# A change to a kernel

A Trainium2 kernel in Tile for eight cores. Each change is traced through the code before it is run; then its result is given, and at the end why.

## The inputs

From the reference program:

~~~python
kernel_name = 'mk_seq_preln_d1_jaxref_r8_5037b3'
~~~

The reference program's inputs, by name, type and shape, before any split over the cores:

~~~text
L0_attn_x: bfloat16 [8, 512, 128]
L0_attn_norm_w: bfloat16 [128]
L0_attn_Wq: bfloat16 [128, 128]
L0_attn_Wk: bfloat16 [128, 128]
L0_attn_Wv: bfloat16 [128, 128]
L0_attn_Wqf: bfloat16 [8, 16]
L0_attn_Wkf: bfloat16 [8, 16]
L0_attn_Wout: bfloat16 [256, 128]
L0_ffn_gate_W: bfloat16 [128, 8]
L0_ffn_mlp_W1: bfloat16 [4, 128, 512]
L0_ffn_mlp_b1: bfloat16 [4, 512]
L0_ffn_mlp_W2: bfloat16 [4, 512, 128]
L0_ffn_mlp_b2: bfloat16 [4, 128]
L0_ffn_kan_ln_g0: bfloat16 [4, 128]
L0_ffn_kan_ln_b0: bfloat16 [4, 128]
L0_ffn_kan_sl_W0: bfloat16 [4, 1024, 256]
L0_ffn_kan_sl_b0: bfloat16 [4, 256]
L0_ffn_kan_ln_g1: bfloat16 [4, 256]
L0_ffn_kan_ln_b1: bfloat16 [4, 256]
L0_ffn_kan_sl_W1: bfloat16 [4, 2048, 128]
L0_ffn_kan_sl_b1: bfloat16 [4, 128]
~~~

## The kernel

This version passes the check below.

~~~python
from contextlib import ExitStack, nullcontext
import numpy as np
from concourse import mybir
from concourse.bass import MemoryType
BF = mybir.dt.bfloat16
F32 = mybir.dt.float32
U32 = mybir.dt.uint32
ALU = mybir.AluOpType
AF = mybir.ActivationFunctionType
AX = mybir.AxisListType
CAP = 96
GRID = [-1.2 + 0.2 * i for i in range(8)]
NEG = -30000.0
SC = 1.0 / (8.0 ** 0.5)
def input_shard_spec():
    return {"L0_attn_x": (("core_a", "core_b", "hbm"), None, None)}
def tables():
    p = np.arange(128)[:, None]
    f = np.arange(128)[None, :]
    t = np.arange(64)[None, :]
    ms = np.where((p >= t) & (p <= t + 64), 0.0, NEG)
    pt = p % 64
    mt = np.where((f >= pt) & (f <= pt + 64), 0.0, NEG)
    mt0 = np.where(f < 64, NEG, mt)
    r8 = np.where((p < 8) & (f % 8 == p), 1.0, 0.0)
    sec = (p % 32) // 8
    cst = np.concatenate([(p % 32 == 0) * 1.0, (sec == 2) * -1.0, (p % 32 == 0) * 1.0 - (sec == 3)], axis=1)
    parts = [
        ("ident", np.eye(128)),
        ("tri", (p < f) * 1.0),
        ("caus", (p <= f) * 1.0),
        ("ms", ms),
        ("mt", mt),
        ("mt0", mt0),
        ("bdm", (p // 8 == f // 8) * 0.5),
        ("r8", r8),
        ("iot", np.broadcast_to(np.arange(1, CAP + 1)[None, :], (128, CAP))),
        ("ioe", np.broadcast_to(np.arange(8)[None, :], (128, 8))),
        ("cst", cst),
    ]
    off, n = {}, 0
    for k, a in parts:
        off[k] = (n, n + a.shape[1])
        n += a.shape[1]
    return np.concatenate([np.asarray(a, np.float32) for _, a in parts], axis=1), off
def kernel(tc, ins, outs, dump=None):
    nc = tc.nc
    out = outs[0]
    V, S, G, T, SY = nc.vector, nc.scalar, nc.gpsimd, nc.tensor, nc.sync
    if dump is None:
        dump = lambda n, t: None
    with ExitStack() as es:
        cp = es.enter_context(tc.tile_pool(name="const", bufs=1))
        wp = es.enter_context(tc.tile_pool(name="work", bufs=3))
        bp = es.enter_context(tc.tile_pool(name="big", bufs=1))
        pst = es.enter_context(tc.tile_pool(name="ps_s", bufs=4, space=MemoryType.PSUM))
        psm = es.enter_context(tc.tile_pool(name="ps_m", bufs=1, space=MemoryType.PSUM))
        psf = es.enter_context(tc.tile_pool(name="ps_f", bufs=2, space=MemoryType.PSUM))
        psy = es.enter_context(tc.tile_pool(name="ps_y", bufs=1, space=MemoryType.PSUM))
        def score_bank(shape=(128, 512), dt=F32, name="sb"):
            return pst.tile(list(shape), dt, name=name, tag="s")
        def misc_bank(shape=(128, 512), dt=F32, name="mb"):
            return psm.tile(list(shape), dt, name=name, tag="m")
        def ffn_bank(shape=(128, 512), dt=F32, name="fb"):
            return psf.tile(list(shape), dt, name=name, tag="f")
        tab, off = tables()
        table = nc.inline_tensor(tab.astype(mybir.dt.np(BF)), name="tables")
        x_sb = cp.tile([128, 4, 128], BF, name="x_sb")
        xin = ins["L0_attn_x"][0].rearrange("(c p) d -> p c d", p=128)
        cb = cp.tile([128, tab.shape[1]], BF, name="cb")
        wqkv = cp.tile([128, 3, 128], BF, name="wqkv")
        wqf = cp.tile([8, 2, 16], BF, name="wqf")
        rows = cp.tile([8, 128], BF, name="rows")
        nrow = cp.tile([1, 128], BF, name="nrow")
        SY.dma_start(out=x_sb[:, 0, :], in_=xin[:, 0, :])
        S.dma_start(out=x_sb[:, 1, :], in_=xin[:, 1, :])
        SY.dma_start(out=x_sb[:, 2, :], in_=xin[:, 2, :])
        S.dma_start(out=x_sb[:, 3, :], in_=xin[:, 3, :])
        S.dma_start(out=nrow[:], in_=ins["L0_attn_norm_w"][None, :])
        SY.dma_start(out=cb[:], in_=table[:])
        S.dma_start(out=wqkv[:, 0, :], in_=ins["L0_attn_Wq"][:, :])
        SY.dma_start(out=wqkv[:, 1, :], in_=ins["L0_attn_Wk"][:, :])
        SY.dma_start(out=wqf[:, 0, :], in_=ins["L0_attn_Wqf"][:, :])
        S.dma_start(out=wqf[:, 1, :], in_=ins["L0_attn_Wkf"][:, :])
        SY.dma_start(out=wqkv[:, 2, :], in_=ins["L0_attn_Wv"][:, :])
        SY.dma_start(out=rows[0:4, :], in_=ins["L0_ffn_kan_ln_g0"][:, :])
        SY.dma_start(out=rows[4:8, :], in_=ins["L0_ffn_kan_ln_b0"][:, :])
        wout = cp.tile([128, 2, 128], BF, name="wout")
        SY.dma_start(out=wout[:], in_=ins["L0_attn_Wout"].rearrange("(k p) d -> p k d", p=128))
        gate = cp.tile([128, 8], BF, name="gate")
        SY.dma_start(out=gate[:], in_=ins["L0_ffn_gate_W"][:, :])
        def tb(name):
            return cb[:, off[name][0]:off[name][1]]
        ident, tri, caus, iot = tb("ident"), tb("tri"), tb("caus"), tb("iot")
        mS, mT, mT0 = tb("ms"), tb("mt"), tb("mt0")
        MT = mybir.EngineType
        first = es.enter_context(ExitStack())
        first.enter_context(tc.manual_schedule(engines={MT.Pool, MT.DVE, MT.PE, MT.Activation}))
        onesb = cp.tile([128, 128], BF, name="onesb")
        zer = cp.tile([128, 288], BF, name="zer")
        V.memset(zer[:], 0.0)
        V.memset(onesb[:], 1.0)
        mhalf = cp.tile([128, 8], F32, name="mhalf")
        V.memset(mhalf[:], -0.5)
        epsz = cp.tile([128, 2, 16], F32, name="epsz")
        V.memset(epsz[:, 0, :], 1e-6)
        V.memset(epsz[:, 1, :], 0.0)
        gbt = cp.tile([128, 8], F32, name="gbt")
        for i in range(8):
            V.memset(gbt[:, i:i + 1], -0.5 * GRID[i])
        wq_e = cp.tile([128, 16, 4, 8], BF, name="wq_e")
        wl_e = cp.tile([128, 16, 4, 8], BF, name="wl_e")
        wk_e = cp.tile([128, 16, 4, 8], BF, name="wk_e")
        V.memset(wk_e[:, :, 0, :], 0.0)
        V.memset(wq_e[:, :, 0, :], 0.0)
        V.memset(wl_e[:], 0.0)
        va = cp.tile([128, 4, 16, 9], BF, name="va")
        vw = cp.tile([128, 4, 16, 9], BF, name="vw")
        V.memset(va[:, :, :, 8:9], 1.0)
        V.memset(vw[:, :, :, 8:9], 1.0)
        V.memset(vw[0:64, 0, :, 8:9], 0.0)
        hT = cp.tile([128, 64 + 512], BF, name="hT")
        hTl = cp.tile([128, 64 + 512], BF, name="hTl")
        V.memset(hT[:, 0:64], 0.0)
        V.memset(hTl[:, 0:64], 0.0)
        kx = cp.tile([128, 4, 64 + 512], BF, name="kx")
        V.memset(kx[:, :, 0:64], 0.0)
        qlb = cp.tile([128, 2, 4, 4, 128], BF, name="qlb")
        qmb = cp.tile([128, 2, 4, 4, 128], BF, name="qmb")
        qab = cp.tile([128, 2, 4, 2, 2, 2, 64], BF, name="qab")
        mex = cp.tile([128, 2, 4, 2, 4, 32], BF, name="mex")
        def zero(eng, t):
            n = len(t.shape)
            names = " ".join("abcdefg"[:n - 1])
            v = t.rearrange("p %s -> p (%s)" % (names, names)).bitcast(F32)
            if eng is S:
                S.copy(v.rearrange("p (a b) -> p a b", b=128), zer[:, 0:256].bitcast(F32)[:, None, :].broadcast_to([128, v.shape[1] // 128, 128]))
            else:
                eng.memset(v, 0.0)
        st = cp.tile([128, 4, 6], F32, name="st")
        mv = cp.tile([128, 4, 2], F32, name="mv")
        hv = cp.tile([128, 4], F32, name="hv")
        hs = cp.tile([128, 4], F32, name="hs")
        ve = cp.tile([128, 4], F32, name="ve")
        s1 = cp.tile([128, 4], F32, name="s1")
        h_sb = cp.tile([128, 4, 128], F32, name="h_sb")
        res = cp.tile([128, 4, 128], F32, name="res")
        idf = cp.tile([128, 128], F32, name="idf")
        gatef = cp.tile([128, 8], F32, name="gatef")
        cst = cp.tile([128, 3], F32, name="cst")
        ioe = cp.tile([128, 8], F32, name="ioe")
        colp = cp.tile([128, 9], F32, name="colp")
        zero(G, mex[:])
        zero(G, qab[:, 0])
        def warm(n):
            ps = psy.tile([128, 288], F32, name="ps_warm", tag="y")
            for _ in range(n):
                T.matmul(ps[:], lhsT=zer[:, 0:128], rhs=zer[:], start=True, stop=True, skip_group_check=True)
        warm(16)
        for a in (0, 2):
            for c in (a, a + 1):
                V.bn_stats(st[:, c, :], x_sb[:, c, :])
                V.bn_aggr(mv[:, c, :], st[:, c, :])
            V.tensor_scalar(hv[:, a:a + 2], mv[:, a:a + 2, 1], 1.0 + 1e-6, 1e-11, ALU.mult, ALU.add)
            G.tensor_tensor(hs[:, a:a + 2], hv[:, a:a + 2], mhalf[:, 0:2], ALU.pow)
        V.tensor_single_scalar(ve[:], mv[:, :, 1], 1e-5, ALU.add)
        G.tensor_tensor(s1[:], ve[:], mhalf[:, 0:4], ALU.pow)
        for t in (qlb[:, 0], qmb[:, 0], qab[:, 1], qlb[:, 1], qmb[:, 1]):
            zero(G, t)
        V.tensor_copy(idf[:], ident)
        V.tensor_copy(cst[:], tb("cst"))
        V.tensor_copy(ioe[:], tb("ioe"))
        onesrow, coq, cok = cst[:, 0:1], cst[:, 1:2], cst[:, 2:3]
        w0 = cp.tile([128, 4, 8, 256], BF, name="w0")
        w0in = ins["L0_ffn_kan_sl_W0"].rearrange("e (p g) f -> p e g f", g=8)
        for e in range(4):
            SY.dma_start(out=w0[:, e], in_=w0in[:, e])
        sb0 = cp.tile([128, 4, 256], BF, name="sb0")
        g1bc = cp.tile([128, 4, 256], BF, name="g1bc")
        SY.dma_start(out=g1bc[:], in_=ins["L0_ffn_kan_ln_g1"][None, :, :].broadcast_to([128, 4, 256]))
        b1r = cp.tile([8, 128], BF, name="b1r")
        for t in range(2):
            SY.dma_start(out=b1r[4 * t:4 * t + 4], in_=ins["L0_ffn_kan_ln_b1"][:, 128 * t:128 * t + 128])
        b1c = cp.tile([128, 2, 4], F32, name="b1c")
        w1 = cp.tile([128, 4, 2, 8, 128], BF, name="w1")
        w1in = ins["L0_ffn_kan_sl_W1"].rearrange("e (t p g) o -> p e t g o", t=2, g=8)
        for e in range(4):
            SY.dma_start(out=w1[:, e], in_=w1in[:, e])
        sb1 = cp.tile([128, 4, 128], BF, name="sb1")
        mw1 = cp.tile([128, 4, 512], BF, name="mw1")
        SY.dma_start(out=mw1[:], in_=ins["L0_ffn_mlp_W1"].rearrange("e k f -> k e f"))
        mb1 = cp.tile([128, 4, 512], BF, name="mb1")
        mw2 = cp.tile([128, 4, 4, 128], BF, name="mw2")
        SY.dma_start(out=mw2[:], in_=ins["L0_ffn_mlp_W2"].rearrange("e (p t) o -> p e t o", t=4))
        mb2 = cp.tile([128, 4, 128], BF, name="mb2")
        ps = misc_bank((128, 2), BF, "ps_nw")
        T.transpose(ps[:, 0:1], nrow[:], ident[0:1, 0:1])
        V.tensor_copy(colp[:, 8:9], ps[:, 0:1])
        g0c, b0c = colp[:, 0:4], colp[:, 4:8]
        nw = colp[:, 8:9]
        ps = score_bank((128, 128), BF, "ps_wqT")
        T.transpose(ps[:], wqkv[:, 0, :], ident)
        wqT = cp.tile([128, 128], BF, name="wqT")
        psw = ps
        ps12 = score_bank((16, 256), F32, "ps_t12")
        r8 = cb[0:8, off["r8"][0]:off["r8"][1]]
        T.matmul(ps12[:, 0:128], lhsT=wqf[:, 0, :], rhs=r8, start=True, stop=True)
        T.matmul(ps12[:, 128:256], lhsT=wqf[:, 1, :], rhs=r8, start=True, stop=True)
        warm(2)
        t12 = cp.tile([16, 256], BF, name="t12")
        bd = cp.tile([128, 128], BF, name="bd")
        def wexp(w, i):
            V.tensor_copy(w[:, :, 1:4, :], wqkv[:, i, :].rearrange("p (h d) -> p h d", d=8)[:, :, None, :].broadcast_to([128, 16, 3, 8]))
        def h_cast(c):
            V.tensor_scalar(h_sb[:, c, :], x_sb[:, c, :], mv[:, c, 0:1], hs[:, c:c + 1], ALU.subtract, ALU.mult)
        def h_transpose(c):
            ps = ffn_bank((128, 128), F32, "ps_hT")
            T.transpose(ps[:], h_sb[:, c, :], idf[:])
            hsl = slice(64 + 128 * c, 192 + 128 * c)
            S.activation(hT[:, hsl], ps[:], AF.Copy, scale=nw)
            V.scalar_tensor_tensor(hTl[:, hsl], ps[:], nw, hT[:, hsl], ALU.mult, ALU.subtract)
        h_cast(0)
        h_cast(1)
        wexp(wk_e, 1)
        wexp(wq_e, 0)
        h_transpose(0)
        h_transpose(1)
        S.copy(t12[:], ps12[:])
        S.copy(wqT[:], psw[:])
        warm(4)
        ps = misc_bank((128, 128), F32, "ps_bd")
        T.matmul(ps[:], lhsT=t12[:, 0:128], rhs=t12[:, 128:256], start=True, stop=True)
        V.tensor_mul(bd[:], ps[:], tb("bdm"))
        def lin_weights():
            ps = misc_bank((128, 128), F32, "ps_wl")
            T.matmul(ps[:], lhsT=wqT[:], rhs=bd[:], start=True, stop=True)
            V.tensor_copy(wl_e[:, :, 1, :], ps[:].rearrange("p (h d) -> p h d", d=8))
            ps = ffn_bank((128, 8), BF, "ps_rows")
            T.transpose(ps[:], rows[:], ident[0:8, 0:8])
            V.tensor_copy(colp[:, 0:8], ps[:])
        qx = cp.tile([128, 4, 512], BF, name="qx")
        ql = cp.tile([128, 4, 512], BF, name="ql")
        def wcols(w, j):
            return w[:, 4 * j:4 * j + 4].rearrange("p a b c -> p (a b c)")
        def qk(a):
            ts_, hs_ = slice(256 * a, 256 * a + 256), slice(64 + 256 * a, 320 + 256 * a)
            for j in range(4):
                ps = score_bank((128, 2, 256), name="ps_qk")
                for i, w in enumerate((wk_e, wq_e)):
                    T.matmul(ps[:, i, :], lhsT=wcols(w, j), rhs=hT[:, hs_], start=(i == 0), stop=False, skip_group_check=True)
                    T.matmul(ps[:, i, :], lhsT=wcols(w, j), rhs=hTl[:, hs_], start=False, stop=True, skip_group_check=True)
                hi = wp.tile([128, 2, 256], BF, name="hi", tag="a", bufs=13)
                S.activation(hi[:], ps[:], AF.Identity, bias=onesrow)
                if True:
                    V.scalar_tensor_tensor(kx[:, j, hs_], hi[:, 0, :], cok, ps[:, 0, :], ALU.mult, ALU.add)
                    V.scalar_tensor_tensor(qx[:, j, ts_], hi[:, 1, :], coq, ps[:, 1, :], ALU.mult, ALU.add)
                if a == 0 and j == 0:
                    lin_weights()
                if a == 0 and j == 3:
                    h_cast(2)
                    h_cast(3)
                yield
            for j in (0, 2):
                ps = score_bank((128, 2, 256), name="ps_ql")
                for i in range(2):
                    T.matmul(ps[:, i, :], lhsT=wcols(wl_e, j + i), rhs=hT[:, hs_], start=True, stop=True)
                S.activation(ql[:, j:j + 2, ts_], ps[:], AF.Identity, bias=onesrow)
                yield
        def vproj(c):
            ps = misc_bank((128, 2, 128), F32, "ps_v")
            for b in range(2):
                hsl = slice(64 + 128 * c - 64 * b, 192 + 128 * c - 64 * b)
                T.matmul(ps[:, b, :], lhsT=hT[:, hsl], rhs=wqkv[:, 2, :], start=True, stop=False)
                T.matmul(ps[:, b, :], lhsT=hTl[:, hsl], rhs=wqkv[:, 2, :], start=False, stop=True)
            V.tensor_copy(va[:, c, :, 0:8], ps[:, 0, :].rearrange("p (h d) -> p h d", d=8))
            S.copy(vw[:, c, :, 0:8], ps[:, 1, :].rearrange("p (h d) -> p h d", d=8))
        x1 = cp.tile([128, 4, 128], F32, name="x1")
        x2f = cp.tile([128, 4, 128], F32, name="x2f")
        x1p = cp.tile([128, 2, 2, 128], F32, name="x1p")
        x2b = cp.tile([128, 4, 128], BF, name="x2b")
        xk = cp.tile([128, 4, 128], BF, name="xk")
        lg = cp.tile([128, 4, 8], F32, name="lg")
        tp = cp.tile([128, 4, 8], F32, name="tp")
        ix = cp.tile([128, 4, 8], U32, name="ix")
        st2 = cp.tile([128, 4, 6], F32, name="st2")
        mv2 = cp.tile([128, 4, 2], F32, name="mv2")
        pv2 = cp.tile([128, 4, 2], F32, name="pv2")
        rs2 = cp.tile([128, 4, 2], F32, name="rs2")
        def spread(c):
            tsl = slice(128 * c, 128 * c + 128)
            for g in range(4):
                rg = slice(32 * g, 32 * g + 32)
                V.tensor_copy(qab[rg, c % 2, :, g % 2, :, g // 2, :], qx[rg, :, tsl].rearrange("p j (b t) -> p j b t", t=64))
            for g in range(4):
                rg = slice(32 * g, 32 * g + 32)
                G.tensor_copy(qlb[rg, c % 2, :, g, :], ql[rg, :, tsl])
        def row_max(c, p):
            for b in range(2):
                ps = score_bank((128, 4, 128), name="sa")
                mask = mT0 if c == 0 and b == 0 else mT
                T.matmul(ps[:], lhsT=ident, rhs=mask[:, None, :].broadcast_to([128, 4, 128]), start=True, stop=False, skip_group_check=True)
                t0 = 128 * c + 64 * b
                for j in range(4):
                    T.matmul(ps[:, j, :], lhsT=qab[:, c % 2, j, p, b].rearrange("p a t -> p (a t)"), rhs=kx[:, j, t0:t0 + 128],
                             start=False, stop=(j == 3), skip_group_check=True)
                V.tensor_reduce(mex[:, c % 2, :, b, p, 0], ps[:], axis=AX.X, op=ALU.max, negate=True)
            V.tensor_copy(mex[:, c % 2, :, :, p + 2, 0], mex[:, c % 2, :, :, p, 0])
            return []
        def put_max(c):
            ps = misc_bank((128, 4, 2, 2, 64), BF, "ps_qm")
            for j in range(4):
                for b in range(2):
                    T.transpose(ps[:, j, b].rearrange("p a t -> p (a t)"), mex[:, c % 2, j, b].rearrange("p a k -> p (a k)"), ident)
            for g in range(4):
                rg = slice(32 * g, 32 * g + 32)
                V.tensor_add(qmb[rg, c % 2, :, g, :].rearrange("p j (b t) -> p j b t", b=2), ps[rg, :, :, g // 2, :],
                             qx[rg, :, 128 * c:128 * c + 128].rearrange("p j (b t) -> p j b t", b=2))
        ys = {}
        def open_y(c):
            ys[c] = psy.tile([128, 2, 16, 9], F32, name="y", tag="y")
            T.matmul(ys[c][:].rearrange("p a b c -> p (a b c)"), lhsT=zer[:, 0:128], rhs=zer[:], start=True, stop=False, skip_group_check=True)
        def linear(c, cc, p):
            out_ = []
            for j in (2 * p, 2 * p + 1):
                ps = score_bank((128, 4, 128), name="sl")
                T.matmul(ps[:], lhsT=kx[:, j, 64 + 128 * cc:192 + 128 * cc], rhs=qlb[:, c % 2, j], start=True, stop=True)
                a = wp.tile([128, 4, 128], BF, name="a", tag="a", bufs=13)
                S.activation(a[:], ps[:], AF.Square)
                if cc == c:
                    G.affine_select(a[:], a[:], [[0, 4], [1, 128]], ALU.is_ge, 0.0, base=0, channel_multiplier=-1)
                out_.append(lambda a=a, j=j: [T.matmul(ys[c][:, 0, 4 * j + g, :], lhsT=a[:, g, :], rhs=va[:, cc, 4 * j + g, :], start=False, stop=False, skip_group_check=True)
                                              for g in range(4)])
            return out_
        def window(c, p):
            out_ = []
            def av(j, pp):
                for g in range(4):
                    h = 4 * j + g
                    for b in range(2):
                        T.matmul(ys[c][64 * b:64 * b + 64, 1, h, :], lhsT=pp[:, b, g, :], rhs=(vw if b == 0 else va)[:, c, h, :],
                                 start=False, stop=(h == 15), skip_group_check=True)
            for j in (2 * p, 2 * p + 1):
                ps = score_bank((128, 2, 4, 64), name="sw")
                T.matmul(ps[:].rearrange("p b g t -> p (b g t)"), lhsT=ident, rhs=mS[:, None, :].broadcast_to([128, 8, 64]), start=True, stop=False, skip_group_check=True)
                for b in range(2):
                    t0, tq = 128 * c + 64 * b, 64 * b
                    T.matmul(ps[:, b], lhsT=kx[:, j, t0:t0 + 128], rhs=qmb[:, c % 2, j, :, tq:tq + 64], start=False, stop=(b == 1), skip_group_check=True)
                pp = wp.tile([128, 2, 4, 64], BF, name="p", tag="a", bufs=13)
                S.activation(pp[:], ps[:], AF.Exp, scale=SC)
                out_.append(lambda j=j, pp=pp: av(j, pp))
            return out_
        def close(c):
            y = ys[c]
            zr = wp.tile([128, 2, 16], F32, name="zr", tag="zr")
            V.tensor_add(zr[:], y[:, :, :, 8], epsz[:])
            V.reciprocal(zr[:], zr[:])
            cat = wp.tile([128, 2, 16, 8], BF, name="cat", tag="cat")
            V.tensor_mul(cat[:].rearrange("p a h d -> p (a h) d"), y[:, :, :, 0:8].rearrange("p a h d -> p (a h) d"),
                         zr[:].rearrange("p a h -> p (a h)")[:, :, None].broadcast_to([128, 32, 8]))
            yield
            ps = misc_bank((128, 2, 128), BF, "ps_cT")
            for k in range(2):
                T.transpose(ps[:, k, :], cat[:, k].rearrange("p a b -> p (a b)"), ident)
            catT = wp.tile([128, 2, 128], BF, name="catT", tag="catT")
            S.copy(catT[:], ps[:])
            yield
            ps = misc_bank((128, 128), F32, "ps_o")
            for k in range(2):
                T.matmul(ps[:], lhsT=catT[:, k, :], rhs=wout[:, k, :], start=(k == 0), stop=(k == 1))
            V.tensor_add(x1[:, c, :], ps[:], res[:, c, :])
            SY.dma_start(out=x1p[64 * (c % 2):64 * (c % 2) + 64, c // 2].rearrange("p j d -> p (j d)"), in_=x1[:, c, :])
            V.bn_stats(st2[:, c, :], x1[:, c, :])
            V.bn_aggr(mv2[:, c, :], st2[:, c, :])
            V.tensor_single_scalar(pv2[:, c, 0:1], mv2[:, c, 1:2], 1e-5, ALU.add)
            V.tensor_scalar(pv2[:, c, 1:2], mv2[:, c, 1:2], 1.0 + 1e-5, 1e-10, ALU.mult, ALU.add)
            G.tensor_tensor(rs2[:, c, :], pv2[:, c, :], mhalf[:, 0:2], ALU.pow)
            yield
            V.tensor_scalar(x2f[:, c, :], x1[:, c, :], mv2[:, c, 0:1], rs2[:, c, 0:1], ALU.subtract, ALU.mult)
            ps = misc_bank((128, 128), F32, "ps_x2T")
            T.transpose(ps[:], x2f[:, c, :], idf[:])
            x2T = wp.tile([128, 128], F32, name="x2T", tag="x2T")
            S.copy(x2T[:], ps[:])
            V.tensor_scalar(xk[:, c, :], x1[:, c, :], mv2[:, c, 0:1], rs2[:, c, 1:2], ALU.subtract, ALU.mult)
            G.tensor_copy(x2b[:, c, :], x2f[:, c, :])
            yield
            ps = misc_bank((128, 8), F32, "ps_lg")
            T.matmul(ps[:], lhsT=x2T[:], rhs=gatef[:], start=True, stop=True)
            V.tensor_copy(lg[:, c, :], ps[:])
            V.max(tp[:, c, :], lg[:, c, :])
            V.max_index(ix[:, c, :], tp[:, c, :], lg[:, c, :])
        fin = cp.tile([128, 4, 128], BF, name="fin")
        ixf = cp.tile([128, 4, 2], F32, name="ixf")
        oh = cp.tile([128, 4, 2, 8], F32, name="oh")
        dl = cp.tile([128, 4], F32, name="dl")
        th = cp.tile([128, 4], F32, name="th")
        wk12 = cp.tile([128, 4, 2], F32, name="wk12")
        wf = cp.tile([128, 4, 2, 8], F32, name="wf")
        wfb = cp.tile([128, 4, 8], BF, name="wfb")
        sel = cp.tile([128, 4, 8], BF, name="sel")
        posm = cp.tile([128, 4, 8], BF, name="posm")
        P = [bp.tile([128, 2, 8, CAP], BF, name="P%d" % i) for i in range(2)]
        def router(c):
            V.tensor_copy(ixf[:, c], ix[:, c, 0:2])
            V.tensor_tensor(oh[:, c], ioe[:, None, :].broadcast_to([128, 2, 8]), ixf[:, c, :, None].broadcast_to([128, 2, 8]), ALU.is_equal)
            V.tensor_add(sel[:, c], oh[:, c, 0], oh[:, c, 1])
            yield
            ps = misc_bank((128, 8), F32, "ps_pos")
            T.matmul(ps[:], lhsT=tri, rhs=sel[:, c, :], start=True, stop=(c % 2 == 0))
            if c % 2:
                T.matmul(ps[:], lhsT=onesb[:], rhs=sel[:, c - 1, :], start=False, stop=True)
            V.scalar_tensor_tensor(posm[:, c, :], ps[:], 1.0, sel[:, c, :], ALU.add, ALU.mult)
            for es_ in (slice(4, 8), slice(0, 4)):
                V.tensor_tensor(P[c // 2][:, c % 2, es_, :], iot[:, None, :].broadcast_to([128, 4, CAP]),
                                posm[:, c, es_, None].broadcast_to([128, 4, CAP]), ALU.is_equal)
        def weights(c):
            V.tensor_sub(dl[:, c:c + 1], tp[:, c, 0:1], tp[:, c, 1:2])
            S.activation(th[:, c:c + 1], dl[:, c:c + 1], AF.Tanh, scale=0.5)
            V.tensor_scalar(wk12[:, c, 0:1], th[:, c:c + 1], 0.5, 0.5, ALU.mult, ALU.add)
            V.tensor_scalar(wk12[:, c, 1:2], th[:, c:c + 1], -0.5, 0.5, ALU.mult, ALU.add)
            V.tensor_mul(wf[:, c], oh[:, c], wk12[:, c, :, None].broadcast_to([128, 2, 8]))
            V.tensor_add(wfb[:, c], wf[:, c, 0], wf[:, c, 1])
        def kan0(hf, bank):
            c0 = 2 * hf
            h0 = bp.tile([128, 4, CAP], F32, name="h0", tag="h0%d" % hf, bufs=1)
            ps = bank((128, 4, CAP), name="ps_g")
            for c in range(2):
                T.matmul(ps[:], lhsT=xk[:, c0 + c, :], rhs=P[hf][:, c, 4:8, :], start=(c == 0), stop=(c == 1))
            for e in range(4):
                S.activation(h0[:, e, :], ps[:, e, :], AF.Identity, bias=b0c[:, e:e + 1], scale=g0c[:, e:e + 1])
            mvz = wp.tile([CAP, 4, 2], F32, name="mvz", tag="mvz%d" % hf, bufs=1)
            stz = wp.tile([CAP, 4, 6], F32, name="stz", tag="stz%d" % hf, bufs=1)
            pz = wp.tile([CAP, 4], F32, name="pz", tag="pz%d" % hf, bufs=1)
            rz = wp.tile([CAP, 4], F32, name="rz", tag="rz%d" % hf, bufs=1)
            dg = bp.tile([CAP, 4, CAP], BF, name="dg", tag="dg%d" % hf, bufs=1)
            zn = bp.tile([CAP, 4, 256], BF, name="zn", tag="zn%d" % hf, bufs=1)
            h1 = bp.tile([128, 2, 4, CAP], F32, name="h1", tag="h1%d" % hf, bufs=1)
            q0s = []
            def basis(g):
                t0 = wp.tile([128, 4, CAP], BF, name="t0", tag="t0%d" % hf, bufs=2)
                S.activation(t0[:], h0[:], AF.Tanh, bias=gbt[:, g:g + 1], scale=0.5)
                q0 = wp.tile([128, 4, CAP], BF, name="q0", tag="q0%d" % hf, bufs=3)
                V.tensor_mul(t0[:], t0[:], t0[:])
                V.tensor_scalar(q0[:], t0[:], -1.0, 1.0, ALU.mult, ALU.add)
                q0s.append(q0)
            def layer(z, i, g):
                for e in (2 * i, 2 * i + 1):
                    T.matmul(z[:, e % 2, :], lhsT=q0s[g][:, e, :], rhs=w0[:, e, g, :], start=(g == 0 and e % 2 == 0), stop=False, skip_group_check=True)
            def norm(z, i):
                for e in (2 * i, 2 * i + 1):
                    T.matmul(z[:, e % 2, :], lhsT=onesb[:, 0:CAP], rhs=sb0[:, e, :], start=False, stop=True, skip_group_check=True)
                for e in (2 * i, 2 * i + 1):
                    V.bn_stats(stz[:, e, :], z[:, e % 2, :])
                    V.bn_aggr(mvz[:, e, :], stz[:, e, :])
                esl = slice(2 * i, 2 * i + 2)
                V.tensor_single_scalar(pz[:, esl], mvz[:, esl, 1], 1e-5, ALU.add)
                G.tensor_tensor(rz[:, esl], pz[:, esl], mhalf[0:CAP, 0:2], ALU.pow)
                for e in (2 * i, 2 * i + 1):
                    V.scalar_tensor_tensor(zn[:, e, :], z[:, e % 2, :], mvz[:, e, 0:1], g1bc[0:CAP, e, :], ALU.subtract, ALU.mult)
                for e in (2 * i, 2 * i + 1):
                    V.tensor_scalar(dg[:, e, :], ident[0:CAP, 0:CAP], rz[:, e:e + 1], None, ALU.mult)
            if hf:
                z = [score_bank((CAP, 2, 256), name="ps_zz%d" % i) for i in range(2)]
            else:
                z = [bank((CAP, 2, 256), name="ps_z%d" % i) for i in range(2)]
            yield
            for g in range(8):
                basis(g)
                for i in range(2):
                    layer(z[i], i, g)
                yield
            for i in range(2):
                norm(z[i], i)
                yield
            for t in range(2):
                ps = bank((128, 4, CAP), F32, "ps_h1")
                for e in range(4):
                    T.matmul(ps[:, e, :], lhsT=zn[:, e, 128 * t:128 * t + 128], rhs=dg[:, e, :], start=True, stop=True)
                V.tensor_add(h1[:, t], ps[:], b1c[:, t, :, None].broadcast_to([128, 4, CAP]))
            H1[hf] = h1
        def slots(hf, bank):
            c0 = 2 * hf
            PT = bp.tile([CAP, 8, 256], BF, name="PT", tag="PT%d" % hf, bufs=1)
            for c in range(2):
                ps = bank((CAP, 8, 128), BF, "ps_PT")
                for e in range(8):
                    T.transpose(ps[:, e, :], P[hf][:, c, e, :], ident)
                S.copy(PT[:, :, 128 * c:128 * c + 128], ps[:])
            ps = bank((CAP, 8), F32, "ps_ws")
            for e in range(8):
                for c in range(2):
                    T.matmul(ps[:, e:e + 1], lhsT=P[hf][:, c, e, :], rhs=wfb[:, c0 + c, e:e + 1], start=(c == 0), stop=(c == 1))
            ws = wp.tile([CAP, 8], F32, name="ws", tag="ws%d" % hf, bufs=1)
            V.tensor_copy(ws[:], ps[:])
            ym = bp.tile([CAP, 8, 128], BF, name="ym", tag="ym%d" % hf, bufs=1)
            SL[hf] = (PT, ws, ym)
        def kan1(hf, bank):
            h1, (PT, ws, ym) = H1[hf], SL[hf]
            q1s = []
            def basis(g):
                t1 = wp.tile([128, 2, 4, CAP], BF, name="t1", tag="t1%d" % hf, bufs=2)
                S.activation(t1[:], h1[:], AF.Tanh, bias=gbt[:, g:g + 1], scale=0.5)
                V.tensor_mul(t1[:], t1[:], t1[:])
                q1 = wp.tile([128, 2, 4, CAP], BF, name="q1", tag="q1%d" % hf, bufs=2)
                V.tensor_scalar(q1[:], t1[:], -1.0, 1.0, ALU.mult, ALU.add)
                q1s.append(q1)
            ps = bank((CAP, 4, 128), name="ps_k1")
            for g in range(8):
                basis(g)
                for e in range(4):
                    for t in range(2):
                        T.matmul(ps[:, e, :], lhsT=q1s[g][:, t, e, :], rhs=w1[:, e, t, g, :], start=(g == 0 and t == 0 and e == 0), stop=False, skip_group_check=True)
                yield
            for e in range(4):
                T.matmul(ps[:, e, :], lhsT=onesb[:, 0:CAP], rhs=sb1[:, e, :], start=False, stop=(e == 3), skip_group_check=True)
            V.tensor_mul(ym[:, 4:8, :], ps[:], ws[:, 4:8, None].broadcast_to([CAP, 4, 128]))
        def mlp(hf, bank):
            PT, ws, ym = SL[hf]
            c0 = 2 * hf
            xg = bp.tile([128, 4, CAP], BF, name="xg", tag="xg%d" % hf, bufs=1)
            ps = bank((128, 4, CAP), name="ps_xg")
            for c in range(2):
                T.matmul(ps[:], lhsT=x2b[:, c0 + c, :], rhs=P[hf][:, c, 0:4, :], start=(c == 0), stop=(c == 1))
            V.tensor_copy(xg[:], ps[:])
            hb = bp.tile([128, 4, 4, CAP], BF, name="hb", tag="hb%d" % hf, bufs=1)
            for e in range(4):
                ps = bank((128, 4, CAP), name="ps_hb")
                for t in range(4):
                    T.matmul(ps[:, t, :], lhsT=mw1[:, e, t::4], rhs=xg[:, e, :], start=True, stop=False)
                    T.matmul(ps[:, t, :], lhsT=mb1[:, e, t::4], rhs=onesb[:, 0:CAP], start=False, stop=True)
                S.activation(hb[:, e], ps[:], AF.Gelu)
            ps = bank((CAP, 4, 128), name="ps_m2")
            for e in range(4):
                for t in range(4):
                    T.matmul(ps[:, e, :], lhsT=hb[:, e, t, :], rhs=mw2[:, e, t, :], start=(t == 0), stop=False)
                T.matmul(ps[:, e, :], lhsT=onesb[:, 0:CAP], rhs=mb2[:, e, :], start=False, stop=True)
            V.tensor_mul(ym[:, 0:4, :], ps[:], ws[:, 0:4, None].broadcast_to([CAP, 4, 128]))
        def combine(hf, bank, more=False):
            PT, ws, ym = SL[hf]
            if more:
                ps = bank((128, 2, 128), F32, "ps_c")
                for j in range(2):
                    for e in range(8):
                        T.matmul(ps[:, j, :], lhsT=PT[:, e, j::2], rhs=ym[:, e, :], start=(e == 0), stop=(e == 7))
                V.tensor_add(fin[:, 2 * hf:2 * hf + 2, :], ps[:], fin[:, 2 * hf:2 * hf + 2, :])
                return
            ps = bank((128, 2, 128), F32, "ps_c")
            order = (4, 5, 6, 7, 0, 1, 2, 3) if hf == 0 else (0, 1, 2, 3, 4, 5, 6, 7)
            for e in order:
                for j in range(2):
                    T.matmul(ps[:, j, :], lhsT=PT[:, e, j::2], rhs=ym[:, e, :], start=(e == order[0] and j == 0), stop=(e == order[-1]), skip_group_check=True)
            V.tensor_add(fin[:, 2 * hf:2 * hf + 2, :], ps[:], x1p[:, hf])
        H1, SL = {}, {}
        def run(avs):
            for f in avs:
                f()
        def drain(g):
            for _ in g:
                pass
        def half0():
            yield from kan0(0, ffn_bank)
            yield
            slots(0, ffn_bank)
            yield
            yield from kan1(0, ffn_bank)
        drain(qk(0))
        spread(0)
        row_max(0, 0)
        row_max(0, 1)
        h_transpose(2)
        h_transpose(3)
        vproj(0)
        put_max(0)
        for k in range(4):
            V.tensor_scalar(res[:, k, :], x_sb[:, k, :], mv[:, k, 0:1], s1[:, k:k + 1], ALU.subtract, ALU.mult)
        for k in range(4):
            G.tensor_add(res[:, k, :], res[:, k, :], x_sb[:, k, :])
        late, state = [], {"y": 0, "chain": None, "wait": False}
        def chain(c):
            yield from close(c)
            yield from router(c)
        def pop():
            c, fs = late[0]
            if c != state["y"]:
                if not state["wait"]:
                    if state["chain"] is not None:
                        drain(state["chain"])
                    state["chain"] = chain(state["y"])
                    next(state["chain"])
                    state["wait"] = True
                    return False
                state["wait"] = False
                state["y"] = c
                open_y(c)
            late.pop(0)
            run(fs)
            return True
        def step(c, f):
            fs = f()
            if fs:
                late.append((c, fs))
            moved = state["wait"]
            if state["chain"] is not None:
                next(state["chain"], None)
            while len(late) > 2:
                if not pop():
                    break
        open_y(0)
        spread(1)
        for t in (sb0, sb1, mb1, mb2):
            G.memset(t[:], 0.0)
        G.tensor_copy(gatef[:], gate[:])
        SY.dma_start(out=sb0[0:1], in_=ins["L0_ffn_kan_sl_b0"][None, :, :])
        SY.dma_start(out=sb1[0:1], in_=ins["L0_ffn_kan_sl_b1"][None, :, :])
        SY.dma_start(out=mb1[0:1], in_=ins["L0_ffn_mlp_b1"][None, :, :])
        SY.dma_start(out=mb2[0:1], in_=ins["L0_ffn_mlp_b2"][None, :, :])
        vproj(1)
        early = half0()
        for c in range(4):
            step(c, lambda: linear(c, c, 0))
            if c < 3:
                step(c, lambda: row_max(c + 1, 0))
            step(c, lambda: linear(c, c, 1))
            if c < 3:
                step(c, lambda: row_max(c + 1, 1))
            if c == 0:
                for _ in qk(1):
                    step(c, lambda: None)
                vproj(2)
                vproj(3)
                ps = misc_bank((128, 2, 4), BF, "ps_b1")
                T.transpose(ps[:].rearrange("p t e -> p (t e)"), b1r[:], ident[0:8, 0:8])
                V.tensor_copy(b1c[:], ps[:])
            for cc in range(c - 1, -1, -1):
                for p in range(2):
                    step(c, lambda: linear(c, cc, p))
            if c < 2:
                spread(c + 2)
            if c < 3:
                put_max(c + 1)
            step(c, lambda: window(c, 0))
            step(c, lambda: window(c, 1))
        drain(state["chain"])
        while late:
            pop()
        first.close()
        drain(chain(3))
        weights(0), weights(1)
        drain(kan0(1, score_bank))
        weights(2), weights(3)
        ps = misc_bank((1, 2, 8), F32, "ps_cnt")
        for c in range(4):
            T.matmul(ps[:, c // 2, :], lhsT=onesb[:, 0:1], rhs=sel[:, c, :], start=(c % 2 == 0), stop=(c % 2 == 1))
        cnt = cp.tile([1, 1], U32, name="cnt")
        V.tensor_reduce(cnt[:], ps[:], axis=AX.XY, op=ALU.max)
        most = nc.values_load(cnt[:], engines=(mybir.EngineType.PE, mybir.EngineType.Activation, mybir.EngineType.DVE, mybir.EngineType.Pool), min_val=0, max_val=256)
        slots(1, score_bank)
        mlp(1, score_bank)
        drain(early)
        drain(kan1(1, score_bank))
        mlp(0, ffn_bank)
        combine(0, ffn_bank)
        combine(1, misc_bank)
        with tc.If(most > CAP):
            for hf in range(2):
                for r in range(1, -(-256 // CAP)):
                    rest = wp.tile([128, 2, 8], BF, name="rest", tag="rest")
                    V.tensor_single_scalar(rest[:], posm[:, 2 * hf:2 * hf + 2, :], float(-CAP * r), ALU.add)
                    for c in range(2):
                        V.tensor_tensor(P[hf][:, c], iot[:, None, :].broadcast_to([128, 8, CAP]),
                                        rest[:, c, :, None].broadcast_to([128, 8, CAP]), ALU.is_equal)
                    drain(kan0(hf, score_bank if hf else ffn_bank))
                    slots(hf, score_bank if hf else ffn_bank)
                    drain(kan1(hf, score_bank if hf else ffn_bank))
                    mlp(hf, score_bank if hf else ffn_bank)
                    combine(hf, misc_bank, more=True)
        dump("x1", x1)
        dump("lg", lg)
        dump("fin", fin)
        every = cp.tile([128, 8, 512], BF, name="every")
        with tc.collective(replica_groups=[list(range(8))], shared_outs=[every[:]], sems=1) as cc:
            (recv,) = cc.sems
            cc.remote_dma_broadcast_einops(every[:], fin[:].rearrange("p c d -> p (c d)"), remote_sem=recv, repeat="R p f -> S p R f")
            cc.wait_inc(recv, 16, acquire=[every[:]])
        for hf in range(2):
            SY.dma_start(out=out[:, 256 * hf:256 * hf + 256, :].rearrange("r (p j) d -> p r (j d)", j=2), in_=every[:, :, 256 * hf:256 * hf + 256])
~~~

## The check

Each version is built for the chip and then run in the instruction-level simulator with its race detector on. The run must end, and the outputs must be finite and agree with the reference within bounds. A version can fail by a data race, a semaphore race, a deadlock, NaN or inf, wrong values, a read of memory that it has not written, or a refusal by the build. The simulator fills memory that was never written with NaN and refuses most reads of bytes that still belong to an earlier tile. Tile gives a tile its slot at its first write; tiles of one tag take their slots in the order in which the code first writes them, while other ready work may be reordered; a deadlock over slots is found when the kernel is built.

## Change 1, to the kernel above

~~~diff
--- before.py
+++ after.py
@@ -218,13 +218,14 @@
             T.transpose(ps[:], h_sb[:, c, :], idf[:])
             hsl = slice(64 + 128 * c, 192 + 128 * c)
             S.activation(hT[:, hsl], ps[:], AF.Copy, scale=nw)
-            V.scalar_tensor_tensor(hTl[:, hsl], ps[:], nw, hT[:, hsl], ALU.mult, ALU.subtract)
+            return lambda: V.scalar_tensor_tensor(hTl[:, hsl], ps[:], nw, hT[:, hsl], ALU.mult, ALU.subtract)
         h_cast(0)
         h_cast(1)
         wexp(wk_e, 1)
         wexp(wq_e, 0)
-        h_transpose(0)
-        h_transpose(1)
+        lows = [h_transpose(0), h_transpose(1)]
+        for f in lows:
+            f()
         S.copy(t12[:], ps12[:])
         S.copy(wqT[:], psw[:])
         warm(4)
@@ -564,16 +565,6 @@
             yield from kan1(0, ffn_bank)
         drain(qk(0))
         spread(0)
-        row_max(0, 0)
-        row_max(0, 1)
-        h_transpose(2)
-        h_transpose(3)
-        vproj(0)
-        put_max(0)
-        for k in range(4):
-            V.tensor_scalar(res[:, k, :], x_sb[:, k, :], mv[:, k, 0:1], s1[:, k:k + 1], ALU.subtract, ALU.mult)
-        for k in range(4):
-            G.tensor_add(res[:, k, :], res[:, k, :], x_sb[:, k, :])
         late, state = [], {"y": 0, "chain": None, "wait": False}
         def chain(c):
             yield from close(c)
@@ -604,32 +595,44 @@
             while len(late) > 2:
                 if not pop():
                     break
+        def bias_rows():
+            G.tensor_copy(gatef[:], gate[:])
+            for t in (sb0, sb1, mb1, mb2):
+                G.memset(t[:], 0.0)
+            SY.dma_start(out=sb0[0:1], in_=ins["L0_ffn_kan_sl_b0"][None, :, :])
+            SY.dma_start(out=sb1[0:1], in_=ins["L0_ffn_kan_sl_b1"][None, :, :])
+            SY.dma_start(out=mb1[0:1], in_=ins["L0_ffn_mlp_b1"][None, :, :])
+            SY.dma_start(out=mb2[0:1], in_=ins["L0_ffn_mlp_b2"][None, :, :])
+            ps = misc_bank((128, 2, 4), BF, "ps_b1")
+            T.transpose(ps[:].rearrange("p t e -> p (t e)"), b1r[:], ident[0:8, 0:8])
+            V.tensor_copy(b1c[:], ps[:])
+        early = half0()
+        row_max(0, 0)
+        row_max(0, 1)
         open_y(0)
+        step(0, lambda: linear(0, 0, 0))
+        lows = [h_transpose(2), h_transpose(3)]
         spread(1)
-        for t in (sb0, sb1, mb1, mb2):
-            G.memset(t[:], 0.0)
-        G.tensor_copy(gatef[:], gate[:])
-        SY.dma_start(out=sb0[0:1], in_=ins["L0_ffn_kan_sl_b0"][None, :, :])
-        SY.dma_start(out=sb1[0:1], in_=ins["L0_ffn_kan_sl_b1"][None, :, :])
-        SY.dma_start(out=mb1[0:1], in_=ins["L0_ffn_mlp_b1"][None, :, :])
-        SY.dma_start(out=mb2[0:1], in_=ins["L0_ffn_mlp_b2"][None, :, :])
-        vproj(1)
-        early = half0()
+        put_max(0)
+        for f in lows:
+            f()
+        vproj(0)
         for c in range(4):
-            step(c, lambda: linear(c, c, 0))
+            if c:
+                step(c, lambda: linear(c, c, 0))
+            step(c, lambda: linear(c, c, 1))
             if c < 3:
                 step(c, lambda: row_max(c + 1, 0))
-            step(c, lambda: linear(c, c, 1))
+            step(c, lambda: window(c, 0))
             if c < 3:
                 step(c, lambda: row_max(c + 1, 1))
+            step(c, lambda: window(c, 1))
             if c == 0:
+                for k in range(4):
+                    V.tensor_scalar(res[:, k, :], x_sb[:, k, :], mv[:, k, 0:1], s1[:, k:k + 1], ALU.subtract, ALU.mult)
+                    G.tensor_add(res[:, k, :], res[:, k, :], x_sb[:, k, :])
                 for _ in qk(1):
                     step(c, lambda: None)
-                vproj(2)
-                vproj(3)
-                ps = misc_bank((128, 2, 4), BF, "ps_b1")
-                T.transpose(ps[:].rearrange("p t e -> p (t e)"), b1r[:], ident[0:8, 0:8])
-                V.tensor_copy(b1c[:], ps[:])
             for cc in range(c - 1, -1, -1):
                 for p in range(2):
                     step(c, lambda: linear(c, cc, p))
@@ -637,8 +640,9 @@
                 spread(c + 2)
             if c < 3:
                 put_max(c + 1)
-            step(c, lambda: window(c, 0))
-            step(c, lambda: window(c, 1))
+                vproj(c + 1)
+            if c == 1:
+                bias_rows()
         drain(state["chain"])
         while late:
             pop()
~~~

### Trace

1. The diff, hunk by hunk.
- `h_transpose` now returns a lambda holding the `hTl` write. It touches the tag "f" bank (2 slots), `hT`, `hTl`.
- `lows` for chunks 0 and 1 are called after both transposes.
- The block after `spread(0)` is removed: `row_max(0, ...)`, `h_transpose(2)`, `h_transpose(3)`, `vproj(0)`, `put_max(0)`, and the `res` lines.
- A new `bias_rows()` holds the `gatef` copy, the memsets of `sb0`, `sb1`, `mb1`, `mb2`, their DMAs, and `ps_b1`/`b1c`.
- The prologue becomes row_max, `open_y(0)`, a step of `linear(0, 0, 0)`, transposes 2 and 3, `spread(1)`, `put_max(0)`, the lows, `vproj(0)`.
- The loop now places both windows before the older linear chunks. `res` moves to c == 0, `vproj(c + 1)` goes to the end of each trip with c < 3, and `bias_rows()` to the end of c == 1.

2. Deferred low parts. Each call has its own `ps`, `hsl` and `c`, so the lambdas bind the right chunk. Two banks of tag "f" are held at once and `bufs=2`. For chunks 0 and 1 the lows run before `ps_rows` asks for a third. For chunks 2 and 3, `spread(1)` and `put_max(0)` lie between; they use no "f" bank. `early = half0()` only creates a generator and is first advanced at `drain(early)`. The readers of `hTl` for chunks 2 and 3 are `qk(1)` and `vproj(2)`, `vproj(3)`, all later. Closed by `for f in lows: f()`.

3. Prologue operands. `row_max(0, p)` reads `qab[:, 0]` from `spread(0)` and `kx` columns 0..191, which `qk(0)` (columns 64..319) and the memset of 0..63 cover. `linear(0, 0, 0)` reads `qlb[:, 0]` and `kx` 64..191. Its late lambdas read `va[:, 0]`; does a pop run them before `vproj(0)`? After that step `late` has length 1 and `while len(late) > 2` is false. `vproj(0)` is traced before the next step. No fault.

4. Trip c = 0 by hand. `late` starts as [L00].
- `linear(0,0,1)`: length 2.
- `row_max(1,0)` returns []; it uses `qab[:, 1]` from `spread(1)` and `kx` 128..319, written.
- `window(0,0)`: length 3, pop L00, length 2. `qmb[:, 0]` came from `put_max(0)`.
- `row_max(1,1)`: no change.
- `window(0,1)`: pop L01, leaving [w00, w01].
- The `res` lines, then six `qk(1)` steps with `None`: no pop, `chain` still None.
- `spread(2)`, `put_max(1)`, `vproj(1)`.

`qmb`, `va` and `vw` for the next trip are thus in place. `res` is written before any `close`.

5. Order within `y`. Windows now precede older linear chunks, so matmuls with `start=False` follow a `stop=True`. Does that lose a sum? `open_y` writes all 288 columns with `start=True`, and later matmuls accumulate; the Trainium skill's PSUM page states that setting `last_mm` has no observable effect on hardware. The columns 0 and 1 of `y` are disjoint as well. Closed.

6. `gatef`. Its only write is `G.tensor_copy(gatef[:], gate[:])`, now inside `bias_rows()`, called by `if c == 1: bias_rows()` at the very end of that trip. Its reader is in `close`: `T.matmul(ps[:], lhsT=x2T[:], rhs=gatef[:], start=True, stop=True)`, after the fourth `yield`. Does `close(0)` pass its fourth yield before the end of trip 1? Trip c = 1, with `late` = [w00, w01] and `y` = 0:
- `linear(1,1,0)`: length 3, pop w00 (c equals y), length 2.
- `linear(1,1,1)`: length 3, pop w01, leaving [L10, L11].
- `row_max(2,0)`: returns [], length 2, no pop.
- `window(1,0)`: length 3. `pop` sees c = 1 and `state["y"]` = 0, `wait` False, so `state["chain"] = chain(0)`; `next` runs to yield 1 (`cat`). It returns False, the loop breaks, length stays 3.
- `row_max(2,1)`: `next(state["chain"], None)` runs to yield 2 (`catT`). The pop then clears `wait`, calls `open_y(1)`, runs L10; length 2.
- `window(1,1)`: next runs to yield 3 (`x1`, `rs2`). Pop L11, leaving [w10, w11].
- cc = 0, p = 0, `linear(1,0,0)`: next runs to yield 4 (`x2T`, `xk`, `x2b`). Pop w10.
- cc = 0, p = 1, `linear(1,0,1)`: next passes yield 4 and traces the `ps_lg` matmul with `rhs=gatef[:]`, `lg[:, 0]`, `V.max` and `V.max_index`, then enters `router(0)` up to its yield.
- Only afterwards come `spread(3)`, `put_max(2)`, `vproj(2)` and `bias_rows()`.

The matmul that reads `gatef` is therefore traced before any write to it.

7. Could another line supply `gatef`, or could scheduling rescue the order? `gatef = cp.tile([128, 8], F32, name="gatef")` only declares it; the DMA fills `gate`, a different BF tile. No memset names `gatef`. Tracing order defines the dependency: a later write after an earlier read is a write-after-read, so the copy may not move ahead of the matmul. `manual_schedule` over Pool and PE, both in their own order, gives no route either. The tile has no slot at that point, since a slot is given at the first write, and its bytes are unwritten. The finding stands on every schedule.

8. The count in step 6, checked on two doubtful points. In `step`, the `next` on the chain comes before the pops, so `window(1,0)` advances the new chain only once, as counted. The range for c = 1, `range(0, -1, -1)`, gives cc = 0 alone, hence two steps. The yields in `close` are after `cat`, `catT`, `rs2` and `x2b`: four. The fifth `next` reaches the matmul, in `linear(1,0,1)`.

9. Remaining moved tiles. `sb0` and `b1c` are read in `kan0`, `sb1` in `kan1`, `mb1` and `mb2` in `mlp`; all run after the loop, so `bias_rows()` at c == 1 is early enough. `w0` and the other weights are untouched. `vproj(2)` and `vproj(3)` at the ends of trips 1 and 2 precede the pops of trips 2 and 3. `ps_b1` takes the single misc slot after `ps_v` has its two readers traced. No second fault here.

10. Slots of tag "a". At most three `late` entries of two tiles each stand open, plus the `hi` tiles of `qk(1)`, whose readers are traced at once. This is under 13, and no slot cycle forms.

11. Weighing. The sole fault is certain: the gate matmul of chunk 0 reads `gatef` before its only write. It may show as a refused read of an unallocated or unwritten tile, or secondarily as NaN in `lg`; the read itself comes first. The forecast is a read of memory never written, with NaN as the lesser alternative.

Verdict before the run: it reads memory that it has not written, or goes out of bounds (chance of passing: 2 in 100).

### Result

The version read memory that it had not written, or went out of bounds.

~~~text
concourse.bass_interp.WorkerFailure: Worker process crashed during simulation: 1 (exit code 1), 2 (exit code 1), 3 (exit code 1), 4 (exit code 1), 5 (exit code 1), 6 (exit code 1), 7 (exit code 1), 8 (exit code 1)
Worker 1 raised RuntimeError: Attempt to read data for sbuf tensor gatef_188 (id: 40) accessed memory that's uninitialized
(The other workers' errors are in this exception's `raised`, and on stderr.)
~~~

## Trying a fix

Step 6 of the trace found this fault. The message names `gatef_188` (id 40), which is the tile `gatef`, and calls the read uninitialized: the `ps_lg` matmul of `close(0)` reads it before `bias_rows()` writes it. The copy alone has to precede the loop.

~~~diff
--- before.py
+++ after.py
@@ -596,6 +596,6 @@
                 if not pop():
                     break
+        G.tensor_copy(gatef[:], gate[:])
         def bias_rows():
-            G.tensor_copy(gatef[:], gate[:])
             for t in (sb0, sb1, mb1, mb2):
                 G.memset(t[:], 0.0)
~~~

The copy is now traced once, after `spread(0)` and before any `close`, so all four gate matmuls follow a full write of `gatef`. Its source `gate` is loaded in the opening block, and no tile or bank is added. The bias tiles stay in `bias_rows()`, whose readers run after the loop. The remaining risk is a second fault that the early stop hid, such as an ordering or slot problem among the moved windows; the recount finds none. Chance of passing: 88 in 100.

The patched version passed the check.

The run confirms that this placement closes the fault and that the early stop hid no second one that the check can find; the patched version was not run on a chip. The patch cures: the write precedes its reads, and the rest of the change stays. It gives up only the copy's late place. "The copy alone has to precede the loop" is too strict: inside trip 0, before `qk(1)`, is also ahead of every `close`.

## Why change 1 failed

The rule comes from the code and the message: Tile takes its dependencies from program order, so a copy traced after a read cannot feed that read. Before the change the copy stood ahead of the loop, and with it ahead of every `close`.

A chip would be harmed too: chunk 0's router logits would be computed from whatever bytes lay in the tile `gatef`, so its tokens would likely go to wrong experts (not run).

The trace in hindsight. The forecast was right. Step 6 decided it by counting the advances of `chain(0)`; the recount agrees.

The message names an sbuf tensor and calls its memory uninitialized, so the read reached a placed tensor. The result settles step 11's doubt over form: an uninitialized read, neither a refused unallocated tile nor NaN in `lg`.

Step 10's "At most three `late` entries" is false: trip 3 has no `row_max` between its windows, so `window(3, 1)` is appended while three entries still wait, which makes four. Four entries hold eight tiles, still under 13, so its conclusion stands. Step 9 found no second fault, and the patched version passes with the rest of `bias_rows()` where the change put it.

To carry over. When a tile's only write is moved into a later helper while its reader sits in a generator advanced by steps, count the `next` calls to find the trip in which the read is first traced, and check that the write comes before it.
